# A change to a kernel

A Trainium2 kernel in raw Bass. Each change is traced through the code before it is run; then its result is given, and at the end why.

## The inputs

From the reference program:

~~~python
kernel_name = 'mk_adj_preln_d2_adj_r2_6a01e2'
_drawn_inputs = setup_inputs
def setup_inputs(seed: int=0):
    np.random.seed(seed)
    _w = jnp.asarray
    def _rec_inputs():
        import jax
        import jax.numpy as jnp
        _gk = jax.random.key(seed)
        x = -0.0005207 + 1.001 * jax.random.normal(jax.random.fold_in(_gk, 1), (8192, 128), jnp.float32)
        _a = jax.random.bernoulli(jax.random.fold_in(_gk, 2), 0.000488281, (8192, 8192))
        _a = jnp.logical_or(_a, jnp.swapaxes(_a, -1, -2))
        _a = jnp.logical_or(_a, jnp.eye(8192, dtype=bool))
        adj = _a.astype(jnp.int32)
        return (x, adj)
    x, adj = _rec_inputs()
    def _L0_gnn_setup():
        import jax, jax.numpy as jnp
        import numpy as np
        ALPHA = 0.2
        NEG_INF = -9000000000000000.0
        key = jax.random.key(seed)
        k1, k2, k3, k4 = jax.random.split(key, 4)
        N, F_in, F_out = (4096, 128, 128)
        x = jax.random.normal(k1, (N, F_in), dtype=jnp.float32)
        adj = jax.random.randint(k2, (N, N), 0, 2, dtype=jnp.int32)
        W = jax.random.normal(k3, (F_in, F_out), dtype=jnp.float32) * (1.0 / np.sqrt(F_in))
        a = jax.random.normal(k4, (2 * F_out, 1), dtype=jnp.float32) * 0.05
        return {'x': x, 'adj': adj, 'W': W, 'a': a}
    _L0_gnn_all = _L0_gnn_setup()
    _L0_gnn_in = {k: v for k, v in _L0_gnn_all.items() if k in ('W', 'a')}
    del _L0_gnn_all
    def _L1_gnn_setup():
        import math
        import jax, jax.numpy as jnp
        import numpy as np
        N = 4096
        F_IN = 128
        F_OUT = 128
        key = jax.random.key(seed)
        ks = jax.random.split(key, 9)
        s = 1.0 / math.sqrt(F_IN)
        return {'x': jax.random.normal(ks[0], (N, F_IN), dtype=jnp.float32), 'adj': jax.random.randint(ks[1], (N, N), 0, 2, dtype=jnp.int32), 'Wq': jax.random.uniform(ks[2], (F_OUT, F_IN), jnp.float32, -s, s), 'bq': jax.random.uniform(ks[3], (F_OUT,), jnp.float32, -s, s), 'Wk': jax.random.uniform(ks[4], (F_OUT, F_IN), jnp.float32, -s, s), 'bk': jax.random.uniform(ks[5], (F_OUT,), jnp.float32, -s, s), 'Wv': jax.random.uniform(ks[6], (F_OUT, F_IN), jnp.float32, -s, s), 'bv': jax.random.uniform(ks[7], (F_OUT,), jnp.float32, -s, s)}
    _L1_gnn_all = _L1_gnn_setup()
    _L1_gnn_in = {k: v for k, v in _L1_gnn_all.items() if k in ('Wq', 'bq', 'Wk', 'bk', 'Wv', 'bv')}
    del _L1_gnn_all
    return {'x': x, 'adj': adj, 'L0_gnn_W': _L0_gnn_in['W'], 'L0_gnn_a': _L0_gnn_in['a'], 'L1_gnn_Wq': _L1_gnn_in['Wq'], 'L1_gnn_bq': _L1_gnn_in['bq'], 'L1_gnn_Wk': _L1_gnn_in['Wk'], 'L1_gnn_bk': _L1_gnn_in['bk'], 'L1_gnn_Wv': _L1_gnn_in['Wv'], 'L1_gnn_bv': _L1_gnn_in['bv']}
def setup_inputs(seed=0):
    import zlib
    import numpy as np
    out = dict(_drawn_inputs(seed))
    spreads = {}
    factors = {'L1_gnn_Wq': 4.857, 'L1_gnn_bq': 8.0, 'L1_gnn_Wk': 4.468, 'L1_gnn_bk': 8.0}
    for name, (base, spread) in spreads.items():
        noise = np.random.default_rng([zlib.crc32(name.encode()), seed]).standard_normal(out[name].shape)
        drawn = base * np.exp(spread * noise) if base else spread * noise
        out[name] = jnp.asarray(drawn.astype(out[name].dtype))
    for name, factor in factors.items():
        out[name] = (out[name] * factor).astype(out[name].dtype)
    return out
~~~

## The kernel

This version passes the check below. Parts that the changes do not touch are left out, as marked.

~~~python
from contextlib import ExitStack
import concourse.bass as bass
from concourse import mybir
P = 128
F32 = mybir.dt.float32
F16 = mybir.dt.float16
BF16 = mybir.dt.bfloat16
I32 = mybir.dt.int32
U32 = mybir.dt.uint32
U16 = mybir.dt.uint16
ALU = mybir.AluOpType
ACT = mybir.ActivationFunctionType
AX = mybir.AxisListType
NEG = -9000000000000000.0
ALPHA = 0.2
EPS = 1e-05
SEGS = 16
PLACE = 64
PARTS = 8
WORDS = 8 * PARTS
DEPTH = 3
ROUND = 1.5 * 2 ** 29
SLOTS = 24
REGULAR = 6
OVER = SLOTS - REGULAR
OWN = 1 + REGULAR
CHUNKS = 3
ROWS = OWN + CHUNKS
QCOLS = CHUNKS * 128
GROUP = 4
QUARTERS = 4
WIDTH = 132
LISTED = 129
DEALT = 155
def two_layer_graph_attention(nc, x, adj, W, a, Wq, bq, Wk, bk, Wv, bv, out):
    N, D = x.shape
    assert D == P and N == SEGS * 512
    T = N // P
    G = T // GROUP
    SCALE = float(D) ** -0.5
    DE = D + 1
    QUARTER = N // QUARTERS
# ... lines 43 to 45 left out
    table0 = nc.dram_tensor("table0", [N + 1, WIDTH], F32, kind="Internal").ap()
    table1 = nc.dram_tensor("table1", [N + 1, D], F32, kind="Internal").ap()
    with ExitStack() as ctx:
        ARENA = 53000
        arena = ctx.enter_context(nc.sbuf_tensor("arena", [P, ARENA], F32))
        psum = ctx.enter_context(nc.psum_tensor("psum", [P, 8, 512], F32))
        sem = lambda name: ctx.enter_context(nc.semaphore(name))
# ... lines 53 to 70 left out
        X = place([T, D])
# ... lines 72 to 114 left out
        S = place([2, 1 + SLOTS])
# ... lines 116 to 209 left out
        bank = lambda n: psum[:, n, :]
        V = [bank(0), bank(1)]
# ... lines 212 to 283 left out
        gap_done = sem("gap_done")
        p_done = sem("p_done")
        weighted_done = sem("weighted_done")
        acc_done = sem("acc_done")
        chained = sem("chained")
# ... lines 289 to 315 left out
        w_mean_done = sem("w_mean_done")
        w_var_done = sem("w_var_done")
        w_sd_done = sem("w_sd_done")
        w_rstd_done = sem("w_rstd_done")
        w_shift_done = sem("w_shift_done")
        w_h_done = sem("w_h_done")
        w_h_kept = sem("w_h_kept")
        w_rows_done = sem("w_rows_done")
        w_h_turned = sem("w_h_turned")
        w_ht_done = sem("w_ht_done")
        w_adj_in = [sem(f"w_adj_in{q}") for q in range(QUARTERS)]
        w_adj_used = [sem(f"w_adj_used{q}") for q in range(QUARTERS)]
        w_u_done = sem("w_u_done")
        w_ut_done = sem("w_ut_done")
        w_cbias_done = sem("w_cbias_done")
        w_s_done = sem("w_s_done")
        w_s_moved = sem("w_s_moved")
        w_penalty_done = sem("w_penalty_done")
        w_leaky_done = sem("w_leaky_done")
        w_masked = sem("w_masked")
        w_pmax_done = sem("w_pmax_done")
        w_nmax_done = sem("w_nmax_done")
        w_exp_done = sem("w_exp_done")
        w_rrec_done = sem("w_rrec_done")
        w_p_turned = sem("w_p_turned")
        w_pt_done = sem("w_pt_done")
        w_pt_used = sem("w_pt_used")
        w_a_done = sem("w_a_done")
        w_at_done = sem("w_at_done")
        w_o_done = sem("w_o_done")
        w_z_done = sem("w_z_done")
        w_zneg_done = sem("w_zneg_done")
        w_zpos_done = sem("w_zpos_done")
        w_zexp_done = sem("w_zexp_done")
        w_y_done = sem("w_y_done")
        w_x_done = sem("w_x_done")
        WCH = 512
        WCHUNKS = N // WCH
        PER_QUARTER = max(QUARTER // WCH, 1)
        WTILES = WCH // P
        wpsS = [bank(0), bank(1)]
        wpsT = [bank(2), bank(3)]
        block = ctx.enter_context(nc.Block())
        PICK, LATE, DONE = 3, 6, 7
        NORM, TURN = 4, 5
        PAIRS = T // 2
        UNITS = T // 2
        def live(t, lag):
            return not isinstance(t, int) or 0 <= t - lag < T
        def at_least(eng, what, n):
            if not isinstance(n, int) or n > 0:
                eng.wait_ge(what, n)
        def unrolled(body, end):
            for g in range(end):
                body(g)
        def bodies(eng, body, lo, hi, end):
            for g in range(lo):
                body(g)
            with eng.Fori(lo, hi) as g:
                body(g)
            for g in range(hi, end):
                body(g)
        def counted(eng, n, body):
            body(0, True)
            with eng.Fori(1, n) as i:
                body(i, False)
        def groups(eng, body):
            body(0, True, G == 1)
            with eng.Fori(1, G - 1) as g:
                body(g, False, False)
            body(G - 1, False, True)
        one = lambda v: v.rearrange("p (o k) -> p o k", o=1)
        @block.sync
        def _(sp):
            for k in range(4):
                sp.dma_start(X[:, 16 * k:16 * k + 16, :], x_tiles[:, 16 * k:16 * k + 16, :]).then_inc(x_in[k], 16)
            def load_adj(tile, k, q):
                sp.dma_start(adj_sb[:, k, q, :], adj[bass.ds(tile * P, P), q * QUARTER:(q + 1) * QUARTER])\
                  .then_inc(adj_in[k][q], 16)
            for n, w in enumerate((W, Wq, Wk, Wv)):
                sp.dma_start(weights[:, n, :], w).then_inc(consts_in, 16)
            for n, v in enumerate((a[0:D, :], a[D:2 * D, :], col(bq), col(bk))):
                sp.dma_start(cols[:, n:n + 1], v).then_inc(consts_in, 16)
            sp.dma_start(bvrow[0:1, :], bv.rearrange("(o d) -> o d", o=1)).then_inc(consts_in, 16)
            for n in range(2):
                for q in range(QUARTERS):
                    load_adj(n, n, q)
            def load_group(g):
                for b in range(GROUP):
                    s = g * GROUP + b
                    if live(s, -2):
                        for q in range(QUARTERS):
                            sp.wait_ge(mask_done, QUARTERS * s + q + 1)
                            load_adj(s + 2, b % 2, q)
                    if b == 2 and (not isinstance(g, int) or 0 <= g - 3 < G):
                        sp.wait_ge(stage_done, (g - 2) * GROUP)
                        sp.dma_start(table1[1:N + 1, :].rearrange("(t p) d -> p t d", p=P)
                                     [:, bass.ds((g - 3) * GROUP, GROUP), :], stage[:, :, :]).then_inc(table1_in, 16)
# ... lines 414 to 416 left out
            with sp.If(whole > 0):
# ... lines 418 to 421 left out
                for layer in range(2):
                    def load_whole(t, first):
                        for q in range(QUARTERS):
                            if layer or not first:
                                sp.wait_ge(w_adj_used[q], t + layer * T)
                            elif q == 0:
                                sp.wait_ge(w_x_again, 16)
                            sp.dma_start(wadj[:, q, :], adj[bass.ds(t * P, P), q * QUARTER:(q + 1) * QUARTER])\
                              .then_inc(w_adj_in[q], 16)
# ... lines 431 to 434 left out
            with sp.Else():
                sp.wait_ge(table1_in, 16 * G)
                def write_out(g):
                    sp.wait_ge(x_done, T + (g + 1) * GROUP)
                    sp.dma_start(out_tiles[:, bass.ds(g * GROUP, GROUP), :], X[:, bass.ds(g * GROUP, GROUP), :])\
                      .then_inc(out_written, 16)
                def own_rows(g):
                    for b in range(GROUP):
                        t = g * GROUP + b
                        sp.wait_ge(summed, T + t - 3)
                        sp.dma_start(Gt[:, b, 0, 0:D], table1[bass.ds(t * P + 1, P), :]).then_inc(self_in[b], 16)
                    if not isinstance(g, int) or g >= 2:
                        write_out(g - 2)
                bodies(sp, own_rows, 2, G, G)
# ... lines 449 to 452 left out
        def _(pool):
# ... lines 454 to 494 left out
            with pool.If(whole > 0):
                for layer in range(2):
# ... lines 497 to 500 left out
                    def copy_rows(i, first):
                        if layer or not first:
                            pool.wait_ge(w_u_done, i + layer * T)
                        nc.gpsimd.tensor_copy(wrows[:, :], wHT[:, bass.ds(i * P, P)]).then_inc(w_rows_done, 1)
# ... lines 505 to 517 left out
        def _(dve):
# ... lines 519 to 536 left out
            DVE_CONSTS = 9 + SEGS
# ... lines 538 to 541 left out
            def hide_diag(tile, k):
                nc.vector.tensor_scalar(off_diag[:, k, :], ident16[:, :], neg_diag[:, bass.ds(tile, 1)], None, ALU.mult)\
                  .then_inc(off_done, 1)
# ... lines 545 to 587 left out
            def keep_turned(i):
                dve.wait_ge(h_turned, i + 1)
                nc.vector.tensor_copy(hT[:, i % 2, :], bank(2 + i % 2)[:, 0:2 * P]).then_inc(hT_done, 1)
            def keep_rows(i):
                ps = bank(4 + i % 2)[:, 0:2 * (D + 2)].rearrange("p (n d) -> p n d", n=2)
                dve.wait_ge(wh_done, i + 1)
                nc.vector.tensor_copy(self_s1[:, 2 * i:2 * i + 2, 1], ps[:, :, D + 1]).then_inc(s1_kept, 1)
                at_least(dve, table0_in[i % 4], 16 * (i // 4))
                nc.vector.tensor_copy(wh_rows[:, i % 4, :, 0:D + 2], ps).then_inc(wh_kept, 1)
            def extract(t, b, n):
                if n == 0:
                    dve.wait_ge(packed, t + 1)
                ins = nc.vector.max(words[:, b // 2, b % 2, 8 * n:8 * n + 8], V[b % 2][:, PLACE * n:PLACE * (n + 1)])
                if n == PARTS - 1:
                    ins.then_inc(top_done, 1)
            DECODE = 11
            def decode(pair, k, tile):
                step = [0]
                def done(ins):
                    ins.then_inc(decoded, 1)
                    step[0] += 1
                def after(n):
                    dve.wait_ge(decoded, DECODE * pair + n)
# ... lines 611 to 643 left out
            def list_tile(tile, pair):
                k, to = tile % 2, dealt[:, tile % GROUP, LISTED:LISTED + SLOTS]
                dve.wait_ge(decoded, DECODE * (pair + 1))
                nc.vector.max(cand[:, k, WORDS:WORDS + 8], second[:, :, k, :]).then_inc(second_done, 1)
                dve.wait_ge(second_done, tile + 1)
                now = cand[:, k, :]
                for n in range(SLOTS // 8):
                    nc.vector.max(to[:, 8 * n:8 * n + 8], now).then_inc(list_top, 1)
                    if n + 1 < SLOTS // 8:
                        dve.wait_ge(list_top, SLOTS // 8 * tile + n + 1)
                        nc.vector.match_replace(cand2[:, n, :], to[:, 8 * n:8 * n + 8], now, -200000.0).then_inc(list_rest, 1)
                        dve.wait_ge(list_rest, (SLOTS // 8 - 1) * tile + n + 1)
                        now = cand2[:, n, :]
            def count(tile, r, pair):
                at = bass.ds(tile, 2)
                dve.wait_ge(list_top, SLOTS // 8 * (tile + 2))
                nc.vector.tensor_scalar(is_listed[:, :, :], dealt[:, r:r + 2, LISTED:LISTED + SLOTS], 0.0, None, ALU.is_gt)\
                  .then_inc(count_done, 1)
                dve.wait_ge(count_done, 4 * pair + 1)
                nc.vector.tensor_reduce(count_all[:, at], is_listed[:, :, :], AX.X, ALU.add).then_inc(count_done, 1)
                dve.wait_ge(count_done, 4 * pair + 2)
                nc.vector.tensor_scalar(over16[:, :], count_all[:, at], -float(REGULAR), 0.0, ALU.add, ALU.max)\
                  .then_inc(count_done, 1)
                nc.vector.tensor_scalar(len_all[:, at], count_all[:, at], -float(REGULAR), 0.0, ALU.add, ALU.max)\
                  .then_inc(count_done, 1)
                nc.vector.tensor_copy(dealt[:, r:r + 2, P:DEALT:DEALT - 1 - P], self_s1[:, at, :]).then_inc(count_kept, 1)
            def split(tile, r, pair):
                at = bass.ds(tile, 2)
                dve.wait_ge(ends_done, pair + 1)
                nc.vector.tensor_tensor(dealt[:, r:r + 2, LISTED + SLOTS], ends_ps, over16[:, :], ALU.subtract).then_inc(split_done, 1)
                nc.vector.scalar_tensor_tensor(out=mid_all[:, at], in0=ends_ps, scalar=-2.0, in1=over16[:, :],
                                               op0=ALU.mult, op1=ALU.add).then_inc(split_done, 1)
                nc.vector.tensor_scalar(end_all[:, at], ends_ps, 1.0, None, ALU.mult).then_inc(split_done, 1)
            def mark(v, b):
                dve.wait_ge(dist_done, v + 1)
                nc.vector.tensor_scalar(mine[:, b, :], dist[:, b % 2, :], len_all[:, v:v + 1], None, ALU.is_lt)\
                  .then_inc(mine_done, 1)
            PICK_STEPS = 5
# ... lines 682 to 685 left out
                def after(n):
                    dve.wait_ge(pick_done, PICK_STEPS * v + n)
# ... lines 688 to 706 left out
            def spread_scores(tt, k, r):
                dve.wait_ge(score_done, tt + 1)
                nc.vector.tensor_tensor(slot_e[:, k, :, :], hot[:, r, :, :], cut_k(l10[:, k, OWN:ROWS], OVER), ALU.mult)\
                  .then_inc(slot_e_done, 1)
            def score0(u, k, r, n):
                dve.wait_ge(rows_in[r], 16 * (ROWS - 1) * n)
                dve.wait_ge(self_done, u + 1)
                nc.vector.tensor_scalar(e10[:, 0:1], self_ps[k][:, D:D + 1], self_s1[:, u, 1:2], None, ALU.add).then_inc(e_done, 1)
                nc.vector.tensor_scalar(e10[:, 1:OWN], Gt[:, r, 1:OWN, D], self_s1[:, u, 1:2], None, ALU.add).then_inc(e_done, 1)
                nc.vector.tensor_tensor(e10[:, OWN:ROWS], Gt[:, r, OWN:ROWS, D], owned_list[:, r, :, DEALT - 1], ALU.add)\
                  .then_inc(e_done, 1)
                dve.wait_ge(e_done, 3 * u + 3)
                nc.vector.scalar_tensor_tensor(out=l10[:, k, :], in0=e10[:, :], scalar=ALPHA, in1=e10[:, :],
                                               op0=ALU.mult, op1=ALU.max).then_inc(score_done, 1)
                spread_scores(u, k, r)
            def maxima(tt, k):
                nc.vector.tensor_tensor(S[:, k, 0:OWN], l10[:, k, 0:OWN], pad_all[:, tt % T, 0:OWN], ALU.add).then_inc(s_done, 1)
                dve.wait_ge(scattered, tt + 1)
                nc.vector.tensor_tensor(S[:, k, OWN:], by_slot_ps[k], pad_all[:, tt % T, OWN:], ALU.add).then_inc(s_done, 1)
                dve.wait_ge(s_done, 2 * tt + 2)
                nc.vector.tensor_reduce(neg_max[:, k, :], S[:, k, :], AX.X, ALU.max, negate=True).then_inc(max_done, 1)
            def below(tt, k):
                dve.wait_ge(max_spread, tt + 1)
                nc.vector.tensor_tensor(gap[:, k, :], l10[:, k, OWN:ROWS], max_ps[k], ALU.add).then_inc(gap_done, 1)
            def weigh(tt, k, r):
                dve.wait_ge(p_done, 2 * tt + 2)
                dve.wait_ge(owned_done, tt + 1)
                nc.vector.tensor_tensor(weighted[:, :, :], owned[:, r, :, :], cut_k(p10[:, k, OWN:ROWS], P), ALU.mult)\
                  .then_inc(weighted_done, 1)
            def add_slot(tt, k, r, c, width):
                if c:
                    dve.wait_ge(chained, OWN * tt + c)
                    nc.vector.scalar_tensor_tensor(out=acc_sb[:, k, 0:width], in0=Gt[:, r, c, 0:width], scalar=p10[:, k, c:c + 1],
                                                   in1=acc_sb[:, k, 0:width], op0=ALU.mult, op1=ALU.add).then_inc(chained, 1)
                else:
                    nc.vector.tensor_scalar(acc_sb[:, k, 0:width], Gt[:, r, 0, 0:width], p10[:, k, 0:1], None, ALU.mult)\
                      .then_inc(chained, 1)
            def add_self(tt, k):
                nc.vector.tensor_scalar(acc_sb[:, k, 0:D + 2], self_ps[k], p10[:, k, 0:1], None, ALU.mult).then_inc(chained, 1)
            def total(tt, k, width):
                dve.wait_ge(acc_done, tt + 1)
                dve.wait_ge(chained, OWN * (tt + 1))
                nc.vector.tensor_tensor(acc_sb[:, k, 0:width], acc_ps[k][:, 0:width], acc_sb[:, k, 0:width], ALU.add)\
                  .then_inc(summed, 1)
                dve.wait_ge(summed, tt + 1)
                nc.vector.reciprocal(rinv[:, k, :], acc_sb[:, k, width - 1:width]).then_inc(rinv_done, 1)
            def finish(w, tt, k):
                at = bass.ds(w, 1)
                at_least(dve, x_done, tt - 1)
                dve.wait_ge(post_done, tt + 1)
                nc.vector.scalar_tensor_tensor(out=y[:, k, :], in0=zexp[:, k, :], scalar=1.0, in1=pos[:, k, :],
                                               op0=ALU.min, op1=ALU.add).then_inc(y_done, 1)
                dve.wait_ge(y_done, tt + 1)
                nc.vector.scalar_tensor_tensor(out=X[:, at, :], in0=y[:, k:k + 1, :], scalar=-1.0, in1=X[:, at, :],
                                               op0=ALU.add, op1=ALU.add).then_inc(x_done, 1)
            def measure(w, b):
                dve.wait_ge(x_done, w + 1)
                nc.vector.bn_stats(stats[:, b, :], X[:, bass.ds(w, 1), :]).then_inc(stats_done, 1)
            def moments(g):
                def after(n):
                    dve.wait_ge(moment1, 9 * g + n)
                dve.wait_ge(stats_done, (g + 1) * GROUP)
                nc.vector.tensor_tensor(m_gap[:, :], stats[:, :, 1], stats[:, :, 4], ALU.subtract).then_inc(moment1, 1)
                nc.vector.tensor_tensor(m_sum[:, :], stats[:, :, 1], stats[:, :, 4], ALU.add).then_inc(moment1, 1)
                nc.vector.tensor_tensor(m_sq[:, :], stats[:, :, 2], stats[:, :, 5], ALU.add).then_inc(moment1, 1)
                after(1)
                nc.vector.scalar_tensor_tensor(out=m_gap[:, :], in0=m_gap[:, :], scalar=0.25, in1=m_gap[:, :],
                                               op0=ALU.mult, op1=ALU.mult).then_inc(moment1, 1)
                after(4)
                nc.vector.scalar_tensor_tensor(out=m_var[:, :], in0=m_sq[:, :], scalar=1.0 / D, in1=m_gap[:, :],
                                               op0=ALU.mult, op1=ALU.add).then_inc(moment1, 1)
            def polish(g):
                def after(n):
                    dve.wait_ge(moment1, 9 * g + n)
                dve.wait_ge(root_done, 2 * g + 2)
                nc.vector.tensor_tensor(m_sq[:, :], m_root[:, :], m_root[:, :], ALU.mult).then_inc(moment1, 1)
                after(6)
                nc.vector.scalar_tensor_tensor(out=m_sq[:, :], in0=m_var[:, :], scalar=EPS, in1=m_sq[:, :],
                                               op0=ALU.add, op1=ALU.mult).then_inc(moment1, 1)
                after(7)
                nc.vector.tensor_scalar(m_sq[:, :], m_sq[:, :], -0.5, 1.5, ALU.mult, ALU.add).then_inc(moment1, 1)
                after(8)
                at_least(dve, stage_done, g * GROUP)
                nc.vector.tensor_tensor(m_rstd[:, :], m_root[:, :], m_sq[:, :], ALU.mult).then_inc(moment1, 1)
                after(9)
                nc.vector.scalar_tensor_tensor(out=m_shift[:, :], in0=m_sum[:, :], scalar=-0.5, in1=m_rstd[:, :],
                                               op0=ALU.mult, op1=ALU.mult).then_inc(shift_done, 1)
            def survey(g):
                for b in range(GROUP):
                    t = g * GROUP + b
                    u, v, w = t - LATE, t - PICK, t - DONE
                    if b % 2 and live(t, 3):
                        split(t - 3, (t - 3) % GROUP, (t - 3) // 2)
                    if live(t, -1):
                        at_least(dve, packed, t)
                        hide_diag(t + 1, (b + 1) % 2)
                    if live(t, LATE):
                        score0(u, u % 2, u % GROUP, u // GROUP + 1)
                    if live(t, DONE):
                        weigh(w, w % 2, w % GROUP)
                    if live(t, PICK):
                        mark(v, v % GROUP)
                    for n in range(PARTS):
                        if n == 0 and live(t, DONE):
                            add_self(w, w % 2)
                        elif n < OWN and live(t, DONE):
                            add_slot(w, w % 2, w % GROUP, n, D + 3)
                        if live(t, 0):
                            extract(t, b, n)
                    if live(t, LATE):
                        maxima(u, u % 2)
                    if live(t, DONE):
                        total(w, w % 2, D + 3)
                    if t < 3:
                        for i in range(12 * t, min(12 * t + 12, UNITS)):
                            keep_turned(i)
                            if i:
                                keep_rows(i - 1)
                        if t == 2:
                            keep_rows(UNITS - 1)
                    if live(t, PICK):
                        pick(v, v % GROUP)
                    if live(t, 1):
                        pair = (t - 1) // 2
                        if b % 2:
                            decode(pair, pair % 2, t - 1)
                        list_tile(t - 1, pair)
                        if b % 2 == 0:
                            count(t - 2, (t - 2) % GROUP, pair)
                    if live(t, DONE):
                        finish(w, w, w % 2)
                        measure(w, w % GROUP)
                    if live(t, LATE):
                        below(u, u % 2)
                    if b == 3 and 0 <= g - 2 < G:
                        polish(g - 2)
                    if b == 2 and 0 <= g - 2 < G:
                        moments(g - 2)
                    if t == T + 3:
                        judge()
                    if t == T + 5:
                        dve.wait_ge(bad_summed, 1)
                        nc.vector.tensor_scalar(flag[0:1, :], bad_ps, 0.5, None, ALU.is_gt).then_inc(flag_done, 1)
            def judge():
                dve.wait_ge(mask_done, QUARTERS * T)
                dve.wait_ge(split_done, 3 * PAIRS)
                nc.vector.tensor_reduce(sums[:, :], sum_all[:, :, :], AX.X, ALU.add).then_inc(bad_done, 1)
                nc.vector.tensor_tensor(counts[:, :], count_all[:, :], self_s1[:, :, 0], ALU.add).then_inc(bad_done, 1)
                nc.vector.tensor_scalar(is_over[:, :], end_all[:, :], float(QCOLS), None, ALU.is_gt).then_inc(bad_done, 1)
                dve.wait_ge(bad_done, 2)
                nc.vector.tensor_tensor(sums[:, :], sums[:, :], counts[:, :], ALU.not_equal).then_inc(bad_done, 1)
                nc.vector.tensor_scalar(is_bare[:, :], counts[:, :], 1.0, None, ALU.is_lt).then_inc(bad_done, 1)
                dve.wait_ge(bad_done, 5)
                nc.vector.tensor_reduce(bad[:, 0:1], sums[:, :], AX.X, ALU.max).then_inc(bad_done, 1)
                nc.vector.tensor_reduce(bad[:, 1:2], is_over[:, :], AX.X, ALU.max).then_inc(bad_done, 1)
                nc.vector.tensor_reduce(bad[:, 2:3], is_bare[:, :], AX.X, ALU.max).then_inc(bad_done, 1)
                dve.wait_ge(bad_done, 8)
                nc.vector.tensor_reduce(bad_row[:, :], bad[:, :], AX.X, ALU.max).then_inc(bad_done, 1)
            unrolled(survey, 19)
            dve.wait_ge(flag_done, 1)
            whole = dve.value_load(flag[0:1, 0:1], min_val=0, max_val=1)
            with dve.If(whole > 0):
                def moments(nth):
                    with dve.Fori(0, T) as i:
                        dve.sem_inc(in_step, 1)
                        nc.vector.bn_stats(stats_w[:, bass.ds(i, 1), :], X[:, bass.ds(i, 1), :]).then_inc(w_stats_done, 1)
                    dve.wait_ge(w_stats_done, nth * T)
                    nc.vector.tensor_tensor(gap_w[:, :], stats_w[:, :, 1], stats_w[:, :, 4], ALU.subtract).then_inc(w_gap_done, 1)
                    nc.vector.tensor_tensor(mean_w[:, :], stats_w[:, :, 1], stats_w[:, :, 4], ALU.add).then_inc(w_mean_done, 1)
                    nc.vector.tensor_tensor(var_w[:, :], stats_w[:, :, 2], stats_w[:, :, 5], ALU.add).then_inc(w_var_done, 1)
                    dve.wait_ge(w_gap_done, 2 * nth - 1)
                    nc.vector.scalar_tensor_tensor(out=gap_w[:, :], in0=gap_w[:, :], scalar=0.25, in1=gap_w[:, :],
                                                   op0=ALU.mult, op1=ALU.mult).then_inc(w_gap_done, 1)
                    dve.wait_ge(w_gap_done, 2 * nth)
                    dve.wait_ge(w_var_done, 2 * nth - 1)
# ... lines 882 to 943 left out
            with dve.Else():
                def prepare(t, b):
                    at = bass.ds(t, 1)
                    nc.vector.tensor_tensor(hot[:, b, :, :], one(iota_over).to_broadcast([P, CHUNKS, OVER]),
                                            slot_all[:, at, :].rearrange("p o (c k) -> p (o c) k", k=1)
                                            .to_broadcast([P, CHUNKS, OVER]), ALU.is_equal).then_inc(hot_done, 1)
                    dve.wait_ge(dist_done, T + t + 1)
                    nc.vector.tensor_scalar(mine[:, b, :], dist[:, b % 2, :], len_all[:, at], None, ALU.is_lt)\
                      .then_inc(mine_done, 1)
                def keep_u(t, b):
                    dve.wait_ge(u_done, t + 1)
                    nc.vector.scalar_tensor_tensor(out=u_row[:, b, P:], in0=u_ps, scalar=SCALE, in1=scaled_bias[:, :],
                                                   op0=ALU.mult, op1=ALU.add).then_inc(u_kept, 1)
                def score1(u, b, k, n):
# ... lines 958 to 960 left out
                    for c in range(CHUNKS):
                        ins = nc.vector.tensor_tensor_reduce(out=prod[:, OWN + c, :], in0=Gt[:, b, OWN + c, 0:DE],
                                                             in1=uq_ps[k][:, c, :], scale=1.0, scalar=0.0, op0=ALU.mult,
                                                             op1=ALU.add, accum_out=l10[:, k, OWN + c:OWN + c + 1])
                    ins.then_inc(score_done, 1)
                    spread_scores(T + u, k, b)
                    for c in range(OWN):
                        ins = nc.vector.tensor_tensor_reduce(out=prod[:, c, :], in0=Gt[:, b, c, 0:DE], in1=u_row[:, b, P:],
                                                             scale=1.0, scalar=0.0, op0=ALU.mult, op1=ALU.add,
                                                             accum_out=l10[:, k, c:c + 1])
                    ins.then_inc(e_done, 1)
                def attend(g):
                    for b in range(GROUP):
# ... lines 974 to 980 left out
                        if live(t, 3):
                            dve.wait_ge(p_done, 2 * (T + t - 3) + 1)
                            for c in range(OWN):
                                add_slot(T + t - 3, m, back, c, DE)
                        if live(t, 2):
                            dve.wait_ge(e_done, 3 * T + t - 1)
                            maxima(T + t - 2, k)
                        if live(t, 3):
                            total(T + t - 3, m, DE)
# ... lines 990 to 993 left out
                        if live(t, 4):
                            finish(t - 4, T + t - 4, k)
                nc.vector.tensor_scalar(scaled_bias[:, :], mix_bias[:, 1, :], SCALE, None, ALU.mult).then_inc(dve_consts, 1)
                dve.wait_ge(dve_consts, DVE_CONSTS + 3)
                unrolled(attend, G + 1)
        @block.scalar
        def _(act):
# ... lines 1001 to 1005 left out
            def read_quarter(tile, k, q, nth):
                act.wait_ge(adj_in[k][q], 16 * nth)
                nc.scalar.activation(mask[:, k, q * QUARTER:(q + 1) * QUARTER], adj_sb[:, k, q, :], ACT.Relu,
                                     accum_out=sum_all[:, bass.ds(tile, 1), q:q + 1].rearrange("p o c -> p (o c)"))\
                  .then_inc(mask_done, 1)
            def start_rows(i):
                at_least(act, h_turned, i - 1)
                for n in range(2):
                    m = 2 * i + n
                    nc.scalar.activation(h_rows[:, i % 2, n, :], X[:, m, :], ACT.Relu, bias=shift[:, m:m + 1],
                                         scale=rstd[:, m:m + 1]).then_inc(h_done, 1)
            def measure_spans(t):
                nc.scalar.activation(dist[:, t % 2, :], iota_odd[:, :], ACT.Abs, bias=mid_all[:, t:t + 1]).then_inc(dist_done, 1)
            for q in range(QUARTERS):
                read_quarter(0, 0, q, 1)
            act.wait_ge(moment0, 5)
            nc.scalar.activation(sd[:, :], var[:, :], ACT.Ln, bias=eps[:, 0:1]).then_inc(root0_done, 1)
            act.wait_ge(root0_done, 1)
            nc.scalar.activation(sd[:, :], sd[:, :], ACT.Exp, scale=-0.5).then_inc(root0_done, 1)
            read_quarter(1, 1, 0, 1)
            act.wait_ge(shift0_done, 1)
            def post(tt, k, src):
                act.wait_ge(rinv_done, tt + 1)
                nc.scalar.activation(pos[:, k, :], src, ACT.Relu, scale=rinv[:, k, :])
                nc.scalar.activation(zexp[:, k, :], src, ACT.Exp, scale=rinv[:, k, :]).then_inc(post_done, 1)
            def prob_rows(tt, k):
                act.wait_ge(max_done, tt + 1)
                nc.scalar.activation(p10[:, k, 0:OWN], S[:, k, 0:OWN], ACT.Exp, bias=neg_max[:, k, :]).then_inc(p_done, 1)
            def prob_over(tt, k):
                act.wait_ge(gap_done, tt + 1)
                nc.scalar.activation(p10[:, k, OWN:ROWS], gap[:, k, :], ACT.Exp).then_inc(p_done, 1)
            def survey(g):
                for b in range(GROUP):
                    t = g * GROUP + b
                    u, v, w = t - LATE, t - PICK, t - DONE
                    def quarter(q):
                        m = t + 2 if q == 0 else t + 1
                        if m < T:
                            if q == 0:
                                act.wait_ge(packed, m - 1)
                            read_quarter(m, m % 2, q, m // 2 + 1)
                    if live(t, DONE):
                        prob_over(w, w % 2)
                    if live(t, PICK):
                        act.wait_ge(split_done, 3 * (v // 2 + 1))
                        at_least(act, mine_done, v - 1)
                        measure_spans(v)
                    quarter(1)
                    quarter(2)
                    if live(t, PICK):
                        act.wait_ge(deal_done, v + 1)
                        nc.scalar.activation(owned_list[:, v % GROUP, :, :], deal_ps[v % 2], ACT.Identity).then_inc(owned_done, 1)
                    if live(t, LATE):
                        prob_rows(u, u % 2)
                    if live(t, DONE):
                        post(w, w % 2, acc_sb[:, w % 2, 0:D])
                    if live(t, NORM):
                        o = t - NORM
                        at_least(act, self_turned, o - GROUP + 1)
                        nc.scalar.activation(Gt[:, o % GROUP, 0, 0:D], X[:, o, :], ACT.Relu, bias=shift[:, o:o + 1],
                                             scale=rstd[:, o:o + 1]).then_inc(self_h_done, 1)
                    if live(t, TURN):
                        o = t - TURN
                        act.wait_ge(self_turned, o + 1)
                        at_least(act, self_done, o)
                        nc.scalar.activation(self_hT[:, :], self_turned_ps[o % 2], ACT.Identity).then_inc(self_hT_done, 1)
                    quarter(3)
                    if t < 3:
                        for i in range(12 * t, min(12 * t + 12, UNITS)):
                            start_rows(i)
                    if b == 3 and 0 <= g - 2 < G:
                        act.wait_ge(moment1, 9 * (g - 2) + 5)
                        nc.scalar.activation(m_root[:, :], m_var[:, :], ACT.Ln, bias=eps[:, 0:1]).then_inc(root_done, 1)
                        act.wait_ge(root_done, 2 * (g - 2) + 1)
                        nc.scalar.activation(m_root[:, :], m_root[:, :], ACT.Exp, scale=-0.5).then_inc(root_done, 1)
                    if b < 2 and 0 <= g - 3 < G:
                        if b == 0:
                            act.wait_ge(shift_done, g - 2)
                            at_least(act, table1_in, 16 * (g - 3))
                        for n in (2 * b, 2 * b + 1):
                            nc.scalar.activation(stage[:, n:n + 1, :], X[:, bass.ds((g - 3) * GROUP + n, 1), :], ACT.Relu,
                                                 bias=m_shift[:, n:n + 1], scale=m_rstd[:, n:n + 1]).then_inc(stage_done, 1)
                    quarter(0)
            unrolled(survey, 19)
            act.wait_ge(flag_done, 1)
            whole = act.value_load(flag[0:1, 0:1], min_val=0, max_val=1)
            with act.If(whole > 0):
                def rows_h(m, to, signal):
                    nc.scalar.activation(to, X[:, bass.ds(m, 1), :], ACT.Relu, bias=shift_w[:, bass.ds(m, 1)],
                                         scale=rstd_w[:, bass.ds(m, 1)]).then_inc(signal, 1)
                for layer in range(2):
                    base = layer * T
                    def freed(i, layer=layer):
                        act.wait_ge(w_h_kept, i + layer * WCHUNKS)
                        act.wait_ge(w_h_turned, i + layer * WCHUNKS)
                    act.wait_ge(w_var_done, 2 * layer + 2)
                    nc.scalar.activation(sd_w[:, :], var_w[:, :], ACT.Sqrt, bias=eps[:, 0:1]).then_inc(w_sd_done, 1)
                    act.wait_ge(w_shift_done, layer + 1)
                    def stage_group(g, first, last):
                        if layer or not first:
                            freed(g)
                        for b in range(GROUP):
                            rows_h(g * GROUP + b, wstage[:, b:b + 1, :], w_h_done)
# ... lines 1109 to 1129 left out
            with act.Else():
                def weigh_owners(tt, k, r):
                    act.wait_ge(p_done, 2 * tt + 2)
                    act.wait_ge(owned_done, tt + 1)
                    act.wait_ge(acc_done, tt)
                    for c in range(CHUNKS):
                        last = nc.scalar.activation(weighted[:, c, :], owned[:, r, c, :], ACT.Identity,
                                                    scale=p10[:, k, OWN + c:OWN + c + 1])
                    last.then_inc(weighted_done, 1)
                act.wait_ge(mine_done, T)
                measure_spans(0)
                def attend(g):
                    for b in range(GROUP):
# ... lines 1143 to 1162 left out
                        if live(t, 2):
                            prob_rows(T + t - 2, k)
                        if live(t, 4):
                            act.wait_ge(o_done, t - 3)
# ... lines 1167 to 1173 left out
        def _(pe):
# ... lines 1175 to 1188 left out
            def pack(tile, k, segments):
                for s in segments:
                    if s % 4 == 0:
                        pe.wait_ge(mask_done, QUARTERS * tile + s // 4 + 1)
                    nc.tensor.matmul(V[k], shifted[:, s, :], mask[:, k, s * 512:(s + 1) * 512], start=(s == 0), stop=False)
            def pack_end(tile, k, n, seg):
                pe.wait_ge(off_done, tile + 1)
                hide = shifted[:, seg, :] if isinstance(seg, int) else \
                    shifted[:, bass.ds(seg, 1), :].rearrange("p o d -> p (o d)")
                nc.tensor.matmul(V[k][:, n * P:(n + 1) * P], hide, off_diag[:, k, :], start=False, stop=False)
                nc.tensor.matmul(V[k], ones16[0:1, :], place16[0:1, :], start=False, stop=True).then_inc(packed, 1)
            pack(0, 0, range(SEGS))
            pack_end(0, 0, 0, 0)
            pe.wait_ge(mixed_sb, 12)
            def turn_rows(i):
                at_least(pe, hT_done, i - 1)
                pe.wait_ge(h_done, 2 * i + 2)
                for n in range(2):
                    last = nc.tensor.transpose(bank(2 + i % 2)[:, n * P:(n + 1) * P],
                                               h_rows[:, i % 2, n, :], ident[:, :])
                last.then_inc(h_turned, 1)
            def project_rows(i):
                pe.wait_ge(hT_done, i + 1)
                at_least(pe, wh_kept, i - 1)
                for n in range(2):
                    last = nc.tensor.matmul(bank(4 + i % 2)[:, n * (D + 2):(n + 1) * (D + 2)], hT[:, i % 2, n * P:(n + 1) * P],
                                            ww[:, :], start=True, stop=True)
                last.then_inc(wh_done, 1)
            def scatter(tt, k, r):
                pe.wait_ge(slot_e_done, tt + 1)
                pe.wait_ge(owned_done, tt + 1)
                for c in range(CHUNKS):
                    last = nc.tensor.matmul(by_slot_ps[k], owned[:, r, c, :], slot_e[:, k, c, :], start=(c == 0),
                                            stop=(c == CHUNKS - 1))
                last.then_inc(scattered, 1)
            def spread_max(tt, k, r):
                pe.wait_ge(max_done, tt + 1)
                for c in range(CHUNKS):
                    last = nc.tensor.matmul(max_ps[k][:, c:c + 1], mine[:, r, c * P:(c + 1) * P], neg_max[:, k, :],
                                            start=True, stop=True)
                last.then_inc(max_spread, 1)
            def sum_up(tt, k, r, width):
                pe.wait_ge(weighted_done, tt + 1)
                for c in range(CHUNKS):
                    last = nc.tensor.matmul(acc_ps[k][:, 0:width], weighted[:, c, :], Gt[:, r, OWN + c, 0:width],
                                            start=(c == 0), stop=(c == CHUNKS - 1))
                last.then_inc(acc_done, 1)
            def survey(g):
                for b in range(GROUP):
                    t = g * GROUP + b
                    u, v, w = t - LATE, t - PICK, t - DONE
                    if live(t, LATE):
                        scatter(u, u % 2, u % GROUP)
                    if live(t, PICK):
                        pe.wait_ge(mine_done, v + 1)
                        at_least(pe, owned_done, v - 1)
                        for c in range(CHUNKS):
                            last = nc.tensor.matmul(deal_ps[v % 2][:, c, :], mine[:, v % GROUP, c * P:(c + 1) * P],
                                                    dealt[:, v % GROUP, :], start=True, stop=True)
                        last.then_inc(deal_done, 1)
                    if live(t, DONE):
                        at_least(pe, summed, w - 1)
                        sum_up(w, w % 2, w % GROUP, D + 3)
                    if live(t, TURN):
                        o = t - TURN
                        pe.wait_ge(self_h_done, o + 1)
                        at_least(pe, summed, o - 2)
                        nc.tensor.transpose(self_turned_ps[o % 2], Gt[:, o % GROUP, 0, 0:D], ident[:, :]).then_inc(self_turned, 1)
                    if live(t, -1):
                        at_least(pe, top_done, t)
                        pack(t + 1, (b + 1) % 2, range(0, 8))
                    if live(t, LATE):
                        spread_max(u, u % 2, u % GROUP)
                    if live(t, -1):
                        pack(t + 1, (b + 1) % 2, range(8, SEGS))
                        pack_end(t + 1, (b + 1) % 2, (b + 1) % GROUP, g + (b + 1) // GROUP)
                    if t < 3:
                        for i in range(12 * t, min(12 * t + 12, UNITS)):
                            turn_rows(i)
                            if i:
                                project_rows(i - 1)
                        if t == 2:
                            project_rows(UNITS - 1)
                    if live(t, TURN):
                        o = t - TURN
                        pe.wait_ge(self_hT_done, o + 1)
                        if o >= 1:
                            pe.wait_ge(e_done, 3 * (o - 1) + 1)
                        if o >= 2:
                            pe.wait_ge(chained, OWN * (o - 2) + 1)
                        nc.tensor.matmul(self_ps[o % 2], self_hT[:, :], ww[:, :], start=True, stop=True).then_inc(self_done, 1)
                    if b % 2 == 0 and live(t, 2):
                        pe.wait_ge(count_done, 4 * (t // 2))
                        nc.tensor.matmul(ends_ps, upto[:, :], over16[:, :], start=True, stop=True).then_inc(ends_done, 1)
                    if t == T + 4:
                        pe.wait_ge(bad_done, 9)
                        pe.wait_ge(owned_done, T)
                        nc.tensor.matmul(bank(2)[:, 480:481], ones[:, 0:P], bad_row[:, :], start=True, stop=True)\
                          .then_inc(bad_summed, 1)
            unrolled(survey, 19)
            pe.wait_ge(flag_done, 1)
            whole = pe.value_load(flag[0:1, 0:1], min_val=0, max_val=1)
            with pe.If(whole > 0):
                for layer in range(2):
                    base = layer * T
                    def turn_chunk(i, first):
                        pe.wait_ge(w_h_done, (i + 1) * WTILES + base)
                        if layer or not first:
                            pe.wait_ge(w_ht_done, i + layer * WCHUNKS)
                        for n in range(WTILES):
                            last = nc.tensor.transpose(wpsT[0][:, n * P:(n + 1) * P], wstage[:, n, :], ident[:, :])
                        last.then_inc(w_h_turned, 1)
# ... lines 1301 to 1303 left out
                    with pe.Fori(0, T) as i:
# ... lines 1305 to 1316 left out
                        def weigh(c):
                            pe.wait_ge(w_pt_done, WCHUNKS * t + c + 1)
                            for n in range(WTILES):
                                last = nc.tensor.matmul(bank(4)[:, 0:P], wH[:, c * WTILES + n, :],
                                                        wPT[:, c % 2, n * P:(n + 1) * P], start=(c == 0 and n == 0),
                                                        stop=(c == WCHUNKS - 1 and n == WTILES - 1))
                            last.then_inc(w_pt_used, 1)
                        for c in range(WCHUNKS):
# ... lines 1325 to 1338 left out
            with pe.Else():
                def attend(g):
                    for b in range(GROUP):
# ... lines 1342 to 1362 left out
                        if live(t, 2):
                            scatter(T + t - 2, k, r)
                        if live(t, 4):
                            pe.wait_ge(accT_done, t - 3)
# ... lines 1367 to 1374 left out
_INS = ['x', 'adj', 'L0_gnn_W', 'L0_gnn_a', 'L1_gnn_Wq', 'L1_gnn_bq', 'L1_gnn_Wk', 'L1_gnn_bk', 'L1_gnn_Wv', 'L1_gnn_bv']
_OUTS = [((8192, 128), 'float32')]
def kernel(**inputs):
# ... lines 1378 to 1383 left out
    for name in _INS:
        a = _np.ascontiguousarray(inputs[name])
        arrays[f"in_{name}_dram"] = a
        args.append(nc.dram_tensor(f"in_{name}_dram", a.shape, _mybir.dt.from_np(a.dtype), kind="ExternalInput").ap())
    for i, (shape, dtype) in enumerate(_OUTS):
        dt = _mybir.dt.from_np(_np.dtype(dtype))
        args.append(nc.dram_tensor(f"out_{i}_dram", shape, dt, kind="ExternalOutput").ap())
# ... lines 1391 to 1394 left out
~~~

## The check

Each version is built for the chip and then run in the instruction-level simulator with its race detector on. The run must end, and the outputs must be finite and agree with the reference within bounds. A version can fail by a data race, a semaphore race, a deadlock, NaN or inf, wrong values, a read of memory that it has not written, or a refusal by the build. The simulator fills memory that was never written with NaN and refuses most reads of bytes that still belong to an earlier tile.

## Change 1, to the kernel above

~~~diff
--- before.py
+++ after.py
@@ -358,6 +358,7 @@
         block = ctx.enter_context(nc.Block())
         PICK, LATE, DONE = 3, 6, 7
         NORM, TURN = 4, 5
+        EARLY = 4
         PAIRS = T // 2
         UNITS = T // 2
         def live(t, lag):
@@ -800,23 +801,36 @@
                     if live(t, -1):
                         at_least(dve, packed, t)
                         hide_diag(t + 1, (b + 1) % 2)
-                    if live(t, LATE):
+                    ahead = t > T + PICK
+                    if live(t, LATE) and not ahead:
                         score0(u, u % 2, u % GROUP, u // GROUP + 1)
                     if live(t, DONE):
                         weigh(w, w % 2, w % GROUP)
                     if live(t, PICK):
                         mark(v, v % GROUP)
+                    if live(t, LATE) and ahead:
+                        dve.wait_ge(self_done, u + 1)
                     for n in range(PARTS):
-                        if n == 0 and live(t, DONE):
+                        if n == 0 and live(t, DONE) and w < T - 1:
                             add_self(w, w % 2)
-                        elif n < OWN and live(t, DONE):
+                        elif n < OWN and live(t, DONE) and (w < T - 1 or n >= EARLY):
                             add_slot(w, w % 2, w % GROUP, n, D + 3)
                         if live(t, 0):
                             extract(t, b, n)
-                    if live(t, LATE):
+                    if live(t, LATE) and not ahead:
                         maxima(u, u % 2)
                     if live(t, DONE):
                         total(w, w % 2, D + 3)
+                    if live(t, LATE) and ahead:
+                        finish(w, w, w % 2)
+                        measure(w, w % GROUP)
+                        score0(u, u % 2, u % GROUP, u // GROUP + 1)
+                        maxima(u, u % 2)
+                    if u == T - 1:
+                        dve.wait_ge(p_done, 2 * u + 1)
+                        add_self(u, u % 2)
+                        for n in range(1, EARLY):
+                            add_slot(u, u % 2, u % GROUP, n, D + 3)
                     if t < 3:
                         for i in range(12 * t, min(12 * t + 12, UNITS)):
                             keep_turned(i)
@@ -833,7 +847,7 @@
                         list_tile(t - 1, pair)
                         if b % 2 == 0:
                             count(t - 2, (t - 2) % GROUP, pair)
-                    if live(t, DONE):
+                    if live(t, DONE) and not (live(t, LATE) and ahead):
                         finish(w, w, w % 2)
                         measure(w, w % GROUP)
                     if live(t, LATE):
@@ -1055,10 +1069,13 @@
                     if live(t, PICK):
                         act.wait_ge(deal_done, v + 1)
                         nc.scalar.activation(owned_list[:, v % GROUP, :, :], deal_ps[v % 2], ACT.Identity).then_inc(owned_done, 1)
-                    if live(t, LATE):
+                    ahead = t > T + PICK
+                    if live(t, LATE) and not ahead:
                         prob_rows(u, u % 2)
                     if live(t, DONE):
                         post(w, w % 2, acc_sb[:, w % 2, 0:D])
+                    if live(t, LATE) and ahead:
+                        prob_rows(u, u % 2)
                     if live(t, NORM):
                         o = t - NORM
                         at_least(act, self_turned, o - GROUP + 1)
@@ -1237,7 +1254,8 @@
                 for b in range(GROUP):
                     t = g * GROUP + b
                     u, v, w = t - LATE, t - PICK, t - DONE
-                    if live(t, LATE):
+                    ahead = t > T + PICK
+                    if live(t, LATE) and not ahead:
                         scatter(u, u % 2, u % GROUP)
                     if live(t, PICK):
                         pe.wait_ge(mine_done, v + 1)
@@ -1249,6 +1267,8 @@
                     if live(t, DONE):
                         at_least(pe, summed, w - 1)
                         sum_up(w, w % 2, w % GROUP, D + 3)
+                    if live(t, LATE) and ahead:
+                        scatter(u, u % 2, u % GROUP)
                     if live(t, TURN):
                         o = t - TURN
                         pe.wait_ge(self_h_done, o + 1)
~~~

### Trace

1. Hunks in order.
 - Constant: `EARLY = 4`.
 - DVE survey: `ahead = t > T + PICK`. For ahead trips `score0`, `maxima`, `finish` and `measure` move behind `total`, and a `self_done` wait stands before the slot loop. The last tile's `add_self` and slots 1 to 3 move one trip earlier behind a `p_done` wait. Touched: e10, l10, slot_e, S, `self_ps`, `by_slot_ps`, acc_sb, p10, `chained`.
 - DVE tail: the old `finish`/`measure` place is skipped for ahead trips.
 - ACT: `prob_rows` goes behind `post` for ahead trips (S, p10, `p_done`).
 - PE: `scatter` goes behind `sum_up` for ahead trips (`by_slot_ps`, `scattered`).

2. Which trips change? N = 8192, so T = 64, G = 16, and `unrolled(survey, 19)` gives t = 0..75. `T + PICK` is 67, so ahead means t ≥ 68. `live(t, LATE)` needs t - 6 ≤ 63, so only t = 68 (u = 62, w = 61) and t = 69 (u = 63, w = 62) reorder. At t = 70, u = 64 is not live and w = 63. All three engines use the same predicate. At t = 67 the old order holds. The early block runs at t = 69 only.

3. Is each piece of work done once?
 - At t = 68 and 69 `finish(61)` and `finish(62)` run in the new block, and `not (live(t, LATE) and ahead)` removes them from the tail. At t = 70 the tail runs `finish(63)` and `measure(63)`. It precedes `moments(15)` (b = 2, g = 17), which needs `stats_done` 64.
 - `chained`, with OWN = 7: tile 62 goes 434 to 441 in t = 69's loop. Then `add_self(63)` gives 442, and slots 1, 2, 3 wait for 442, 443, 444 and end at 445. At t = 70, n = 0..3 fail both tests; n = 4, 5, 6 wait for 445, 446, 447 and end at 448. `total(63)` waits for `OWN * (tt + 1)` = 448. The sum is unchanged, so the second layer's bases hold.

4. Does `p_done` still number correctly? ACT at t = 68: `prob_over(61)` 124, `post(61)`, `prob_rows(62)` 125. At t = 69: 126, then `prob_rows(63)` 127. At t = 70: `prob_over(63)` 128. The new `dve.wait_ge(p_done, 2 * u + 1)` is 127, exactly `prob_rows(63)`. All these increments come from one engine, whose queue the Trainium skill calls strict FIFO, so no other increment can stand in. `weigh(63)` waits for 128.

5. Deadlock at t = 68?
 - DVE: `weigh(61)` needs `prob_over(61)`, hence `below(61)` of t = 67. `self_done` 63 comes from PE's t = 67 matmul.
 - `add_self` and the slots follow, then `total(61)` needs `sum_up(61)`, which PE now issues before `scatter(62)`. It needs only `weigh(61)` and old sums.
 - `finish(61)` needs `post(61)`, which ACT now issues before `prob_rows(62)`. Had it stayed behind, ACT would have waited for `max_done` 63 while DVE waited for `post_done`; the move removes that cycle.
 - `score0(62)` releases `scatter(62)`, which releases `maxima(62)`, which releases `prob_rows(62)` and `spread_max(62)`.
 - PE's transpose(63) follows `scatter`, ACT turns it after `prob_rows(62)`, and the self matmul for o = 63 needs `e_done` 187 (first step of `score0(62)`) and `chained` 428 (`add_self(61)`). Both come from this trip without needing that matmul. The chain ends.

6. Deadlock at t = 69? The wait for `self_done` 64 is met by step 5's matmul. PE then issues its `bad_done` 9 matmul, whose input DVE finished at t = 67, then `sum_up(62)` and `scatter(63)`. DVE goes `total(62)`, `finish(62)`, `score0(63)`, `maxima(63)`. ACT reaches `prob_rows(63)` after `post(62)`, both released by then, so 127 arrives. `below(63)` waits for `spread_max(63)`, which needs only `max_done` 64. The flag read at `T + 5` stays last. No cycle.

7. Does early work overwrite live SBUF? `add_self(63)` writes acc_sb[:, 1], last read by ACT's `post(61)`; `finish(61)` at t = 68 waited for `post_done` 62. p10[:, 1, 0:7] was last read for tile 61, long before `max_done` 64. ACT writes p10[:, 1, 7:10] in `prob_over(63)` only after `below(63)`, which DVE issues behind the early slots, and `weigh(63)` waits for that write before the later slots. Gt[:, 3, 1..3] was covered by `score0(63)`'s `rows_in` wait. Refill of Gt column 0 in layer two waits on `summed`, 64 for slot 3, after every read. The Pool refill lines are left out, but no first-layer tile follows 63.

8. Does the moved `score0` disturb buffers? e10 and l10[:, k] are written later than before, each step ordered by `e_done` and `score_done`. slot_e[:, k] was last read by `scatter(60)` or `scatter(61)`, both consumed by their `maxima`. S[:, k] of two tiles back was consumed before its `p_done`. zexp and pos at parity k are rewritten by `post` only after `rinv_done`, which follows the `finish` of two tiles earlier.

9. PSUM conflicts: the Trainium skill says two engines on one bank × quadrant collide even at disjoint columns. At t = 68 and 69, `add_self(w)` reads `self_ps` while the next self matmul could write the other half. The new `self_done` wait, `u + 1`, is the one `score0` used to supply; PE's next write waits for `e_done` of `score0(u)`, now after `add_self(w)`. Closed, even if both halves share a bank. `total` reads acc_ps while PE is held at `scatter` by `slot_e_done`; also closed.

10. What runs beside `add_self(63)` at t = 69? It reads self_ps[1] between `maxima(63)` and `below(63)`, and PE may then be writing max_ps[1] in `spread_max(63)`. Nothing orders these two. Do they share a bank? The `self_ps` and `max_ps` placements lie in omitted lines. Printed lines limit it: in the passing code `below(u)` reads max_ps[u % 2] while the self matmul for u + 1 can write self_ps of the other parity, with no wait between, so those pairs lie in different banks. If both self halves share one bank, as the added wait suggests, max_ps is outside it. Only a layout pairing max_ps[1] with self_ps[1] alone would fail. No other PE write is open: transpose(63), the self matmul, `sum_up(62)` and `scatter(63)` are all complete.

11. Legality and arithmetic: `add_self` and `add_slot` are existing instructions with the same operands; `add_slot` still reads no PSUM. Tile 63's sum keeps its order: self, slots 1 to 3, then 4 to 6, then `total`.

12. Weighing: counts, waits and buffer lifetimes close on the printed lines. The riskiest access is `add_self(63)` reading self_ps[1] beside `spread_max(63)`. What closes its data side is `dve.wait_ge(self_done, u + 1)` at t = 69; its bank side rests on step 10's inference. The forecast is a pass, with a bank conflict as the main residual risk.

Verdict before the run: it passes the check (chance of passing: 82 in 100).

### Result

The version passed the check. It also gave the right result on a Trainium2 chip.

## Why change 1 passed

A near version failed with a data race:

~~~text
PsumBankConflict: PSUM bank conflict (core 0): DVE READ(psum) and the earlier PE WRITE(psum) both use PSUM bank 7, partitions 0-31, and nothing orders them: the earlier instruction is PE instruction #2194 and engine DVE is only synchronized with PE instructions through #2193.
Prior Instruction I-22265 :  PE Matmult wait:S[chained]>=421 out=[dt.float32@psum_set+3588:[[4096, 128], [1, 130]]] in=[dt.float32@arena_set+52118:[[53000, 128], [1, 130]], dt.float32@arena_set+16292:[[53000, 128], [1, 128]]] start_tensor_calc=True stop_tensor_calc=True tile_size=(128, 128) tile_position=(0, 0)  update:S[self_done]++1
[cut]
~~~

From that version to this one:

~~~diff
--- before.py
+++ after.py
@@ -809,4 +809,6 @@
                     if live(t, PICK):
                         mark(v, v % GROUP)
+                    if live(t, LATE) and ahead:
+                        dve.wait_ge(self_done, u + 1)
                     for n in range(PARTS):
                         if n == 0 and live(t, DONE) and w < T - 1:
~~~

The easiest break is at t = 68. `score0(62)`, which carried `dve.wait_ge(self_done, u + 1)`, now follows `add_self(61)`, so that read of `self_ps[1]` lost its order against the self matmul of o = 62, issued by PE at t = 67.

The near version lacks only the added `dve.wait_ge(self_done, u + 1)`. In its message, `S[chained]>=421` is `OWN * (o - 2) + 1` = 7 · 60 + 1, so o = 62. The output at 3588 is 4 elements into bank 7 (7 · 512 = 3584), which the message names. The DVE read is likely `add_self(61)`; the cut text does not name it. DVE was synchronized only through #2193, likely the last matmul of `spread_max(61)`, awaited by `below(61)`; the self matmul, #2194, comes next.

With the line, DVE waits for `self_done` 63 before the read. The next self matmul, o = 63, waits for `e_done` 187, the first step of `score0(62)`, now behind `add_self(61)`. At t = 69 the same line demands 64 before `add_self(62)` and the early `add_self(63)`. In the passing kernel `score0`'s own wait stood ahead of `add_self`.

The deciding rule is the message's: one bank and partitions, nothing ordering them. The Trainium skill states the same hazard for the chip, disjoint columns included.

The trace in hindsight. The forecast was right. Step 9 decided it: it named the two `self_ps` halves, the moved wait and the `e_done` hold on the next matmul. Recounted: `p_done` 127 after `prob_rows(63)`, `chained` 441 to 448, `e_done` 187 and `chained` 428 for o = 63 all agree with the code.

Step 10 rested on omitted placements and an inference; step 7 left Pool's refill lines unseen. The message puts `self_ps[0]` in bank 7 and likely `self_ps[1]` too, which makes step 10's condition likely to hold and keeps `max_ps` out of that bank. The passing run reports no conflict between `add_self(63)` and `spread_max(63)`, settling that doubt for the simulator; the chip run gave right values.

To carry over. When a software-pipelined step that carries a semaphore wait is moved behind a PSUM read, check whether that wait also ordered the read against another engine's write to the same bank, including the other half of a double buffer.
